# A change to a kernel

A Trainium2 kernel in raw Bass. Each change is traced through the code before it is run; then its result is given, and at the end why.

## The inputs

From the reference program:

~~~python
kernel_name = 'mk_gnn_resnorm_d1_gnn_r32_7b1ed2'
~~~

The reference program's inputs, by name, type and shape:

~~~text
x: float32 [50000, 160]
src: int32 [50000]
dst: int32 [50000]
edge_attr_16: float32 [50000, 16]
edge_attr_4: float32 [50000, 4]
node_vec1: float32 [50000, 1]
L0_gnn_Wfc1: float32 [16, 64]
L0_gnn_Wfc2: float32 [64, 192]
L0_gnn_Wsc0: float32 [64, 64]
L0_gnn_Wsc1: float32 [32, 32]
L0_gnn_Wl1_0: float32 [64, 64]
L0_gnn_Wl1_1: float32 [32, 32]
L0_gnn_Wl2_s: float32 [96, 64]
L0_gnn_Wl2_v: float32 [96, 32]
L0_gnn_Wa: float32 [96, 1]
~~~

## The kernel

This version passes the check below. Parts that the changes do not touch are left out, as marked.

~~~python
from contextlib import ExitStack
import concourse.bass as bass
from concourse import mybir
P = 128
F32 = mybir.dt.float32
I32 = mybir.dt.int32
ALU = mybir.AluOpType
ACT = mybir.ActivationFunctionType
AX_X = mybir.AxisListType.X
MUL0, MUL1 = 64, 32
VEC = 3 * MUL1
D = MUL0 + VEC
FC_IN, FC_H = 16, 64
HID = MUL0 + MUL1
BLOCK = 8
PAIRS = BLOCK // 2
GROUP = 4
RING = 4
# ... lines 19 to 44 stand in the diff
    NQ = T // 2
    NG = NP // (P * GROUP)
    NT = NP // P
    EP = T * P
    BASE = EP + WINDOW
    ROWS = NP + P
    FILL = max(f for f in range(1, 9) if ROWS // P % f == 0)
    CH = 4
    assert NB > 2 and NG // RING > 2 and NG % 2 == 0 and T <= 512 and NT < CH * P
    inv8, inv32 = MUL0 ** -0.5, MUL1 ** -0.5
    inv96 = HID ** -0.5
    inv_fc = FC_H ** -0.5
    rows = nc.dram_tensor("rows", [BASE + ROWS, AW], F32, kind="Internal").ap()
    starts_dram = nc.dram_tensor("starts_dram", [CH * P], F32, kind="Internal").ap()
    with ExitStack() as ctx:
        def sb(name, shape, dt=F32):
            return ctx.enter_context(nc.sbuf_tensor(name, shape, dt))
        def sem(name):
# ... lines 63 to 69 stand in the diff
        ones = sb("ones", [P, P])
        tile_base = sb("tile_base", [P, NT])
        srcs = sb("srcs", [P, T], I32)
        dsts_i = sb("dsts_i", [P, T], I32)
        dsts = sb("dsts", [P, T])
        shs = sb("shs", [P, T, 4])
# ... lines 76 to 81 stand in the diff
        seq = sb("seq", [P, 2, T], I32)
        greater = sb("greater", [P, T])
        wrong = sb("wrong", [P, 1])
        below = sb("below", [P, CH, T])
# ... lines 86 to 106 left out
        g_moved = sb("g_moved", [P, 1])
        g_row = sb("g_row", [P, 1], I32)
# ... lines 109 to 122 stand in the diff
        win = sb("win", [WP, RING, GROUP, 2, AW])
        xa0 = sb("xa0", [P, 2, GROUP, MUL0])
        xa1 = sb("xa1", [P, 2, GROUP, VEC])
        lab = sb("lab", [WP, 2, GROUP, 2])
        hot = sb("hot", [WP, 2, GROUP, 2, P])
        agg = sb("agg", [P, 2, GROUP, D])
        xt0 = sb("xt0", [P, 2, GROUP // 2, P])
        xt1 = sb("xt1", [VEC, 2, GROUP, P])
        pre = sb("pre", [P, 2, GROUP, D])
        res = sb("res", [P, RING, GROUP, D])
        fin = sb("fin", [P, RING, GROUP, D])
        cnt = sb("cnt", [P, 2, GROUP])
        rcnt = sb("rcnt", [P, 2, GROUP])
        ra = sb("ra", [P, 2, GROUP])
# ... lines 137 to 141 left out
        std = sb("std", [P, RING, GROUP])
        rstd = sb("rstd", [P, RING, GROUP])
# ... lines 144 to 155 stand in the diff
        agg_ps = [ps[:, n:n + 2, :].rearrange("p c (k e) -> p (c k) e", k=2) for n in (2, 6)]
        sc0_ps = ps[:, 4:6, 0:2 * MUL0]
        sc1_ps = ps[:, 4:6, 2 * MUL0:2 * D]
# ... lines 159 to 172 left out
        pads_out = sem("pads_out")
        dsts_ready = sem("dsts_ready")
# ... lines 175 to 180 stand in the diff
        at_tile_i_ready = sem("at_tile_i_ready")
        picked_in = sem("picked_in")
# ... lines 183 to 189 left out
        wrong_summed = sem("wrong_summed")
# ... lines 191 to 197 left out
        gathered = [sem(f"gathered{n}") for n in range(BLOCK)]
# ... lines 199 to 202 left out
        t_ready = sem("t_ready")
# ... lines 204 to 206 left out
        e_ready = sem("e_ready")
        e_out = sem("e_out")
        w_ready = sem("w_ready")
        mid_ready = sem("mid_ready")
        y_ready = sem("y_ready")
        zc_ready = sem("zc_ready")
        zb_ready = sem("zb_ready")
        label_ready = sem("label_ready")
        msg_ready = sem("msg_ready")
        messages_out = [sem(f"messages_out{h}") for h in range(2)]
# ... lines 217 to 255 left out
        def edge_steps(engine, step, between={}):
# ... lines 257 to 268 left out
        def alive(i, j, behind):
            return not isinstance(i, int) or 0 <= PAIRS * i + j - behind < NQ
        def has(i, j, behind):
            return not isinstance(i, int) or PAIRS * i + j - behind >= 0
        def done(i, j, behind=0):
            return PAIRS * i + (j - behind + 1)
# ... lines 275 to 292 left out
        def _(sp):
# ... lines 294 to 297 left out
            sp.dma_start(srcs[:], src_t).then_inc(srcs_in, 16)
            sp.dma_start(wt[:], weights).then_inc(weights_in, 16)
            sp.dma_start(ea_all[:, first[1]], ea_t[:, first[1]]).then_inc(weights_in, 16)
            sp.dma_start(sh_all[:, first[0]], sh_t[:, first[0]]).then_inc(tables_in, 16)
            sp.dma_start(dsts_i[:], dst_t).then_inc(tables_in, 16)
# ... lines 303 to 309 left out
            sp.wait_ge(gathered[BLOCK - 1], 16)
            sp.dma_start(sh_all[:, rest], sh_t[:, rest]).then_inc(rest_in, 16)
            for n in range(REST):
                part = slice((2 + (NB - 2) * n // REST) * P, (2 + (NB - 2) * (n + 1) // REST) * P)
                sp.dma_start(ea_all[:, part], ea_t[:, part]).then_inc(rest_in, 16)
# ... lines 315 to 317 left out
            def store_messages(i):
                for half in range(2):
                    sp.wait_ge(msg_ready, PAIRS * i + (2 * half + 2))
# ... lines 321 to 324 left out
                    ).then_inc(messages_out[half], 16)
            store_messages(0)
            sp.wait_ge(starts_ready, 1)
            with nc.allow_non_contiguous_dma("one number of each tile of nodes, once"):
                sp.dma_start(starts_dram.rearrange("(c p o) -> p c o", p=P, o=1),
                             starts[:].unsqueeze(2)).then_inc(starts_out, 16)
# ... lines 331 to 333 left out
            for b in range(RING):
                sp.dma_start(xin[:, b], tile_rows(table, 0, b)).then_inc(x_in[b], 16)
# ... lines 336 to 339 left out
            for half in range(2):
                sp.wait_ge(messages_out[half], 16 * NB)
            sp.wait_ge(pads_out, 16)
            with sp.If(is_general != 0):
# ... lines 344 to 353 left out
                def load_tile(t):
                    sp.dma_start(g_msg[:], rows[bass.ds(t * P, P), :]).then_inc(g_loaded, 16)
# ... lines 356 to 361 left out
                sp.wait_ge(g_added, 16 * T)
            def step(i, b):
                if group_alive(i, b, 0):
# ... lines 365 to 375 left out
                    if group_has(i, b, RING):
                        sp.wait_ge(pre_ready, groups(i, b, RING))
                        sp.wait_ge(ra_ready, groups(i, b, RING))
                        sp.dma_start(xin[:, b], tile_rows(table, i, b)).then_inc(x_in[b], 16)
# ... lines 380 to 388 left out
        def _(pool):
            nc.gpsimd.memset(ident[:], 0.0).then_inc(consts_set, 1)
            nc.gpsimd.memset(msg[:, :, CNT], 1.0).then_inc(consts_ready, 1)
            nc.gpsimd.memset(ones[:], 1.0).then_inc(consts_ready, 1)
# ... lines 393 to 398 left out
            def more_constants():
                for ap, pattern, base, mult in (
# ... lines 401 to 403 left out
                    nc.gpsimd.iota(ap[:].bitcast(I32), pattern=pattern, base=base,
                                   channel_multiplier=mult).then_inc(iotas_set, 1)
# ... lines 406 to 408 left out
                nc.gpsimd.memset(pads[:, :, LABEL], -1.0).then_inc(pads_ready, 1)
# ... lines 410 to 413 left out
            def step(i, j):
                if not alive(i, j, 0):
                    return
                if j % 2 == 0:
                    for n in range(4):
                        if has(i, j, PAIRS):
                            pool.wait_ge(gathered[2 * j + n], 16 * i)
                    nc.gpsimd.tensor_copy(src_now[:, 2 * j:2 * j + 4],
                                          srcs[:, bass.ds(i * BLOCK + 2 * j, 4)]
                                          ).then_inc(src_ready, 1)
                    pool.wait_ge(src_ready, 2 * i + (j // 2 + 1))
# ... lines 425 to 433 stand in the diff
                pool.wait_ge(at_tile_i_ready, 1)
                for c in range(CH):
                    pool.indirect_dma_start(
                        out=picked[:, c, :], out_offset=None,
                        in_=dst_rows.rearrange("(t p) -> t p", p=P),
                        in_offset=bass.IndirectOffsetOnAxis(ap=at_tile_i[:, c:c + 1], axis=0)
                    ).then_inc(picked_in, 16)
            edge_steps(pool, step, {(0, 1): more_constants, (1, 3): find_windows})
            pool.wait_ge(prepared, 1)
            with pool.If(pool.value_load(general_i[0:1, 0:1], min_val=0, max_val=1) != 0):
                with pool.Fori(0, T) as t:
# ... lines 445 to 447 left out
                    pool.indirect_dma_start(
                        out=rows, out_offset=bass.IndirectOffsetOnAxis(ap=g_row[:, 0:1], axis=0),
                        in_=g_sum[:], in_offset=None, compute_op=ALU.add).then_inc(g_added, 16)
            def step(i, b):
                b0, b3 = b % 2, (b - 3) % 2
                if group_alive(i, b, 0):
# ... lines 454 to 463 stand in the diff
                        pool.wait_ge(hot_ready, groups(i, b, 2))
                    nc.gpsimd.tensor_tensor(
                        lab[:, b0], win[:, b, :, :, LABEL],
                        tile_base[0:WP, bass.ds((RING * i + b) * GROUP, GROUP)].unsqueeze(2)
                        .broadcast_to([WP, GROUP, 2]), ALU.subtract).then_inc(lab_ready, 1)
                if group_alive(i, b, 3):
                    slot = (b - 3) % RING
# ... lines 471 to 474 left out
                    nc.gpsimd.tensor_tensor(res[:, slot], agg[:, b3], pre[:, b3], ALU.add
                                            ).then_inc(res_ready, 1)
            node_steps(pool, step)
        @block.tensor
        def _(pe):
# ... lines 480 to 482 left out
            def step(i, j):
                b0, b1, b2 = j % 2, (j - 1) % 2, (j - 2) % 2
                if alive(i, j, 0):
# ... lines 486 to 496 stand in the diff
                    nc.tensor.matmul(h_ps, wt[:, W_H + j * P:W_H + (j + 1) * P],
                                     eas[:, i, :] if isinstance(i, int)
                                     else eas[:, bass.ds(i, 1), :].squeeze(1),
                                     start=True, stop=True).then_inc(h_ready, 1)
                if alive(i, j, 1):
# ... lines 502 to 538 stand in the diff
            def wait_rest():
                pe.wait_ge(rest_in, 16 + 16 * REST)
            edge_steps(pe, step, {(0, 2): spread_heads, (1, 3): wait_rest})
            pe.wait_ge(prepared, 1)
            with pe.If(pe.value_load(general_i[0:1, 0:1], min_val=0, max_val=1) != 0):
                with pe.Fori(0, T) as t:
# ... lines 545 to 547 left out
            def step(i, b):
                if group_alive(i, b, 0):
# ... lines 550 to 556 left out
                    for k in range(GROUP):
                        last = nc.tensor.transpose(xt1_ps[:, k, :], xa1[:, b % 2, k, :],
                                                   ident[:])
                    last.then_inc(xt_ready, 1)
                if group_alive(i, b, 1):
                    b1 = (b - 1) % 2
# ... lines 563 to 565 left out
                    for k in range(GROUP):
                        for c in range(2):
                            last = nc.tensor.matmul(agg_ps[b1][:, k, 0:SW], hot[:, b1, k, c, :],
                                                    win[:, (b - 1) % RING, k, c, 0:SW],
                                                    start=c == 0, stop=c == 1)
                    last.then_inc(agg_done, 1)
                    pe.wait_ge(xt_out, groups(i, b, 1))
                    if group_has(i, b, 2):
# ... lines 574 to 584 stand in the diff
        @block.scalar
        def _(act):
            act.wait_ge(consts_ready, 4)
            nc.scalar.activation(std[:, 0, 0:1], eps[:], ACT.Silu).then_inc(table_ready, 1)
            def step(i, j):
                b0, b1, b2 = j % 2, (j - 1) % 2, (j - 2) % 2
                if alive(i, j, 0):
                    act.wait_ge(t_ready, done(i, j))
                    if has(i, j, 2):
                        act.wait_ge(e_ready, done(i, j, 2))
                    nc.scalar.activation(t_sb[:, b0].rearrange("p c e -> p (c e)"),
                                         t_ps.rearrange("p c e -> p (c e)"),
                                         ACT.Copy).then_inc(t_out, 1)
                    act.wait_ge(h_ready, done(i, j))
                    if has(i, j, 2):
                        act.wait_ge(w_ready, done(i, j, 2))
                    nc.scalar.activation(h_sb[:, b0, :], h_ps, ACT.Silu,
                                         scale=FC_IN ** -0.5).then_inc(h_out, 1)
                if alive(i, j, 1):
# ... lines 604 to 613 stand in the diff
                    nc.scalar.activation(z[:, b2, :, 0:1 + MUL0], y_ps[:, :, Y_C:YW],
                                         ACT.Copy).then_inc(zc_ready, 1)
            edge_steps(act, step)
            def step(i, b):
                b0, b1 = b % 2, (b - 1) % 2
                if group_alive(i, b, 5):
                    past = (b - 5) % RING
# ... lines 621 to 627 left out
                if group_alive(i, b, 0):
# ... lines 629 to 631 left out
                    nc.scalar.activation(xt0[:, b0].rearrange("p k e -> p (k e)"),
                                         xt0_ps.rearrange("p k e -> p (k e)"), ACT.Copy)
                    nc.scalar.activation(xt1[:, b0].rearrange("p k e -> p (k e)"),
                                         xt1_ps.rearrange("p k e -> p (k e)"),
                                         ACT.Copy).then_inc(xt_out, 1)
                if group_alive(i, b, 2):
# ... lines 638 to 640 left out
                    for k in range(GROUP):
                        last = nc.scalar.activation(agg[:, b0, k, :], agg_ps[b0][:, k, 1:1 + D],
                                                    ACT.Copy, scale=coef[:, b0, k:k + 1])
                    last.then_inc(agg_ready, 1)
                if group_alive(i, b, 5):
# ... lines 646 to 648 left out
                    for k in range(GROUP):
                        last = nc.scalar.activation(fin[:, past, k, :], res[:, past, k, :],
                                                    ACT.Identity, bias=shift[:, past, k:k + 1],
                                                    scale=rstd[:, past, k:k + 1])
                    last.then_inc(fin_ready, 1)
            node_steps(act, step)
# ... lines 655 to 680 stand in the diff
                    if has(i, j, PAIRS):
                        dve.wait_ge(msg_ready, done(i, j, PAIRS))
# ... lines 683 to 689 stand in the diff
                        dve.wait_ge(q_ready, done(i, j, 1))
# ... lines 691 to 716 stand in the diff
                    if has(i, j, 5):
# ... lines 718 to 737 stand in the diff
            def prepare_order():
                dve.wait_ge(order_in, 48)
                nc.vector.tensor_copy(heads[:], heads_i[:]).then_inc(heads_ready, 1)
# ... lines 741 to 743 left out
                for ap in (column, tile_base, bound, node_base, g_label, g_spare):
                    nc.vector.tensor_copy(ap[:], ap[:].bitcast(I32)).then_inc(iotas_ready, 1)
                dve.wait_ge(greater_ready, 1)
                nc.vector.tensor_reduce(wrong[:], greater[:], AX_X, ALU.add
# ... lines 748 to 757 stand in the diff
                                        ).then_inc(tiles_below_ready, 1)
                dve.wait_ge(tiles_below_ready, 1)
# ... lines 760 to 766 left out
            def prepare_starts():
                dve.wait_ge(rest_in, 16 + 16 * REST)
                dve.wait_ge(picked_in, 16 * CH)
                nc.vector.tensor_tensor(picked_below[:], picked[:],
                                        bound[:].unsqueeze(2).broadcast_to([P, CH, P]),
                                        ALU.is_lt).then_inc(picked_below_ready, 1)
                dve.wait_ge(picked_below_ready, 1)
                nc.vector.tensor_reduce(in_tile[:], picked_below[:], AX_X, ALU.add
                                        ).then_inc(in_tile_ready, 1)
                dve.wait_ge(in_tile_ready, 1)
                nc.vector.scalar_tensor_tensor(out=starts[:], in0=at_tile[:], scalar=float(P),
                                               in1=in_tile[:], op0=ALU.mult, op1=ALU.add
                                               ).then_inc(starts_ready, 1)
            def prepare_flag():
                dve.wait_ge(starts_in, 16)
                nc.vector.tensor_tensor(widths[:], start_row[:, 1:NT + 1], start_row[:, 0:NT],
                                        ALU.subtract).then_inc(widths_ready, 1)
                dve.wait_ge(widths_ready, 1)
# ... lines 785 to 793 stand in the diff
                nc.vector.tensor_scalar(general[:], general[:], 1.0, None, ALU.min
                                        ).then_inc(general_ready, 1)
# ... lines 796 to 800 left out
                nc.vector.scalar_tensor_tensor(out=start_i[:], in0=moved_start[:],
                                               scalar=general[:, 0:1],
                                               in1=start_row[:, 0:NT], op0=ALU.mult, op1=ALU.add
                                               ).then_inc(prepared, 1)
            edge_steps(dve, step, {(0, 1): prepare_order, (0, 3): prepare_tiles, (1, 0): clear,
                                   (1, 3): prepare_starts, NB: prepare_flag})
            dve.wait_ge(prepared, 1)
            with dve.If(dve.value_load(general_i[0:1, 0:1], min_val=0, max_val=1) != 0):
                dve.wait_ge(mask_ready, 1)
                dve.wait_ge(zeros_set, 2)
                with dve.Fori(0, T) as t:
# ... lines 812 to 824 left out
                    nc.vector.tensor_scalar(g_moved[:], g_moved[:], g_later[:, 0:1],
                                            float(BASE), ALU.mult, ALU.add
                                            ).then_inc(g_offset_ready, 1)
                    dve.wait_ge(g_offset_ready, t + 1)
                    nc.vector.tensor_tensor(g_row[:], g_moved[:], g_msg[:, LABEL:AW], ALU.add
# ... lines 830 to 832 left out
            def step(i, b):
                b0, past = b % 2, (b - 5) % RING
                if group_alive(i, b, 2):
                    slot = (b - 2) % RING
                    g = groups(i, b, 2)
                    dve.wait_ge(agg_done, g)
                    nc.vector.tensor_scalar(cnt[:, b0], agg_ps[b0][:, :, CNT], 1.0, None,
                                            ALU.max).then_inc(cnt_ready, 1)
# ... lines 841 to 851 stand in the diff
                    nc.vector.reciprocal(rcnt[:, b0], cnt[:, b0]).then_inc(rcnt_ready, 1)
                if group_alive(i, b, 4):
                    dve.wait_ge(res_ready, groups(i, b, 4))
                    if group_has(i, b, 4 + RING):
                        dve.wait_ge(mv_ready, groups(i, b, 4 + RING))
# ... lines 857 to 863 stand in the diff
                if group_alive(i, b, 2):
                    dve.wait_ge(ra_ready, g)
                    nc.vector.tensor_tensor(rr[:, b0], ra[:, b0], ra[:, b0],
                                            ALU.mult).then_inc(rr_ready, 1)
                if group_alive(i, b, 4):
                    nc.vector.bn_stats(stats[:, b, 2, :], res[:, b, 2, :])
                if group_alive(i, b, 2):
                    dve.wait_ge(rr_ready, g)
                    nc.vector.tensor_tensor(coef[:, b0], rr[:, b0], agg_ps[b0][:, :, GATE],
                                            ALU.mult).then_inc(coef_ready, 1)
# ... lines 874 to 876 left out
                if group_alive(i, b, 0):
# ... lines 878 to 880 left out
                    nc.vector.tensor_tensor(
# ... lines 882 to 884 left out
                        .broadcast_to([WP, 2 * GROUP, P]), ALU.is_equal).then_inc(hot_ready, 1)
# ... lines 886 to 890 left out
                if group_alive(i, b, 4):
                    dve.wait_ge(stats_ready, groups(i, b, 4))
                    dve.sem_inc(aggr_go, 1)
                    for k in range(GROUP):
                        last = nc.vector.bn_aggr(mv[:, b, k, :], stats[:, b, k, :])
                    last.then_inc(mv_ready, 1)
                if group_alive(i, b, 5):
                    dve.wait_ge(rstd_ready, groups(i, b, 5))
                    nc.vector.scalar_tensor_tensor(
                        out=shift[:, past], in0=mv[:, past, :, 0], scalar=-1.0,
                        in1=rstd[:, past], op0=ALU.mult, op1=ALU.mult
                    ).then_inc(shift_ready, 1)
            node_steps(dve, step)
def pack_weights(np, Wfc1, Wfc2, Wsc0, Wsc1, Wl1_0, Wl1_1, Wl2_s, Wl2_v, Wa):
    w = np.zeros((P, WC), np.float32)
    for pair in range(PAIRS):
        for s in range(2):
            row = (2 * pair + s) * FC_IN
            col = W_H + pair * P + s * FC_H
            w[row:row + FC_IN, col:col + FC_H] = Wfc1
# ... lines 911 to 933 stand in the diff
def kernel(x, src, dst, edge_attr_16, edge_attr_4, node_vec1, **weights):
    import numpy as np
    import concourse.bacc as bacc
    from concourse.bass_utils import run_bass_kernel_spmd
    x, src, dst, ea, sh, a = (np.asarray(v) for v in
                              (x, src, dst, edge_attr_16, edge_attr_4, node_vec1))
    named = {k.removeprefix("L0_gnn_"): np.asarray(v) for k, v in weights.items()}
    N, E = x.shape[0], src.shape[0]
    NP = (N // (2 * GROUP * P) + 1) * 2 * GROUP * P
    T = -(-E // (BLOCK * P)) * BLOCK
    EP = T * P
    def rows(v, n, fill=0):
        return np.concatenate([v, np.full((n - v.shape[0],) + v.shape[1:], fill, v.dtype)])
    def tiles(v):
        v = v.reshape(T // 4, P, 4, -1).transpose(1, 0, 2, 3)
# ... lines 949 to 955 stand in the diff
        "sh_t": tiles(rows(sh, EP)),
        "ea_t": np.ascontiguousarray(
            rows(ea, EP).reshape(T // BLOCK, 2, P, 4, FC_IN).transpose(1, 3, 4, 0, 2)
        ).reshape(P, T // BLOCK * P),
        "weights": pack_weights(np, **named),
# ... lines 961 to 964 left out
    out = nc.dram_tensor("out", (NP, D), F32, kind="ExternalOutput").ap()
    gnn_kernel(nc, *args, out)
    r = run_bass_kernel_spmd(nc, [arrays], core_ids=[0])
    return r.results[0]["out"][:N]
~~~

## The check

Each version is built for the chip and then run in the instruction-level simulator with its race detector on. The run must end, and the outputs must be finite and agree with the reference within bounds. A version can fail by a data race, a semaphore race, a deadlock, NaN or inf, wrong values, a read of memory that it has not written, or a refusal by the build. The simulator fills memory that was never written with NaN and refuses most reads of bytes that still belong to an earlier tile.

## Change 1, to the kernel above

~~~diff
--- before.py
+++ after.py
@@ -19,26 +19,33 @@
 REST = 6
 EPS = 1e-5
 XW = 1 + D
-QX = XW
-GW = XW + MUL1
+A_COL = MUL0
+X1_COL = MUL0 + 1
+G_X1 = MUL1, MUL1 + XW + X1_COL
+G_Q = 0, G_X1[1] + VEC
+G_A = G_X1[0] + VEC, MUL1 + XW + A_COL
+G_X0 = G_A[0] + 1
+G_ROW = MUL1, MUL1 + XW
+G_BLOCK = 0, G_X1[1]
+GW = 2 * G_Q[1]
 GATE, CNT, LABEL = 0, 1 + D, 2 + D
 SW = 2 + D
 AW = 3 + D
 WP = 96
 WINDOW = 2 * WP
-Y_C = 1 + D
+Y_A = MUL1
+Y_C = Y_A + 1 + D
 YW = Y_C + 1 + MUL0
 W_H = 0
 W_W = W_H + PAIRS * P
-W_E0 = W_W + 4 * P
+W_E0 = W_W + 2 * P
 W_E1 = W_E0 + P
-W_Y0 = W_E1 + P
-W_YB = W_Y0 + 2 * (1 + MUL0)
-W_Y1 = W_YB + 2 * MUL1
+W_YA = W_E1 + 2 * P
+W_Y1 = W_YA + MUL1 + 1 + MUL0
 W_S0 = W_Y1 + VEC + 1 + MUL0
 W_S1 = W_S0 + 2 * MUL0
 WC = W_S1 + VEC
-def gnn_kernel(nc, table, src_t, dst_t, dst_rows, sh_t, ea_t, weights, out):
+def gnn_kernel(nc, table, turned, src_t, dst_t, dst_rows, sh_t, ea_t, weights, out):
     NP = table.shape[0]
     T = src_t.shape[1]
     NB = T // BLOCK
@@ -63,7 +70,7 @@
             return ctx.enter_context(nc.semaphore(name))
         ps = ctx.enter_context(nc.psum_tensor("ps", [P, 8, 512], F32))
         wt = sb("wt", [P, WC])
-        wy = sb("wy", [P, W_S1 + VEC - W_Y0])
+        wy = sb("wy", [P, W_S1 + VEC - W_YA])
         ident = sb("ident", [P, P])
         later_mask = sb("later_mask", [P, P])
         column = sb("column", [P, P])
@@ -76,6 +83,8 @@
         eas = sb("eas", [P, NB, P])
         zeros = sb("zeros", [P, FILL, AW])
         pads = sb("pads", [WP, 2, AW])
+        heads_all = sb("heads_all", [P, 2, T // 2])
+        wrong_sum = sb("wrong_sum", [1, 1])
         heads_i = sb("heads_i", [1, T], I32)
         heads = sb("heads", [1, T])
         bound = sb("bound", [P, CH])
@@ -109,14 +118,13 @@
         g_sum = sb("g_sum", [P, AW])
         g_label = sb("g_label", [P, ROWS // P])
         src_now = sb("src_now", [P, BLOCK], I32)
-        gat = sb("gat", [P, BLOCK, GW])
+        gat = sb("gat", [P, PAIRS, GW])
         sha = sb("sha", [P, PAIRS, 2, 4])
-        x0 = sb("x0", [P, 2, 2, MUL0])
         qprod = sb("qprod", [P, 2, MUL1, 3])
         t_sb = sb("t_sb", [P, 2, 3, P])
         h_sb = sb("h_sb", [P, 2, P])
-        e_sb = sb("e_sb", [P, 2, 3, P])
-        mid = sb("mid", [P, 2, 4, P])
+        e_sb = sb("e_sb", [P, 2, 2, 2 * P])
+        mid = sb("mid", [P, 2, 2, 2 * P])
         z = sb("z", [P, 2, 2, 1 + D])
         msg = sb("msg", [P, BLOCK, AW])
         xin = sb("xin", [P, RING, GROUP, XW])
@@ -144,12 +152,11 @@
         shift = sb("shift", [P, RING, GROUP])
         t_ps = ps[:, 0, 0:3 * P].rearrange("p (c e) -> p c e", e=P)
         h_ps = ps[:, 1, 0:P]
-        e_ps = ps[:, 2, 0:3 * P].rearrange("p (c e) -> p c e", e=P)
-        w_ps = ps[:, 3, :].rearrange("p (c e) -> p c e", e=P)
-        y_ps = ps[:, 4, 0:2 * YW].rearrange("p (s w) -> p s w", s=2)
-        yb_ps = ps[:, 5, 0:2 * MUL1].rearrange("p (s w) -> p s w", s=2)
-        heads_ps = ps[:, 6, 0:T]
-        wrong_ps = ps[0:1, 7, 0:1]
+        e_ps = ps[:, 2:4, 0:2 * P]
+        w_ps = ps[:, 4:6, 0:2 * P]
+        y_ps = ps[:, 6:8, 0:YW]
+        heads_ps = ps[:, 4:6, 2 * P:2 * P + T // 2]
+        wrong_ps = ps[0:1, 4, 2 * P + T // 2:2 * P + T // 2 + 1]
         g_ps = ps[:, 7, 0:SW]
         xt0_ps = ps[:, 0, 0:GROUP // 2 * P].rearrange("p (k e) -> p k e", e=P)
         xt1_ps = ps[0:VEC, 1, :].rearrange("p (k e) -> p k e", k=GROUP)
@@ -175,6 +182,7 @@
         wy_ready = sem("wy_ready")
         heads_ready = sem("heads_ready")
         heads_spread = sem("heads_spread")
+        heads_out = sem("heads_out")
         below_ready = sem("below_ready")
         tiles_below_ready = sem("tiles_below_ready")
         at_tile_ready = sem("at_tile_ready")
@@ -425,9 +433,10 @@
                 if has(i, j, PAIRS):
                     pool.wait_ge(t_ready, done(i, j, PAIRS))
                 pool.sem_inc(gather_go, 1)
-                for n in (2 * j, 2 * j + 1):
+                for s, of in enumerate((turned, table)):
+                    n = 2 * j + s
                     pool.indirect_dma_start(
-                        out=gat[:, n, 0:XW], out_offset=None, in_=table,
+                        out=gat[:, j, G_ROW[s]:G_ROW[s] + XW], out_offset=None, in_=of,
                         in_offset=bass.IndirectOffsetOnAxis(ap=src_now[:, n:n + 1], axis=0)
                     ).then_inc(gathered[n], 16)
             def find_windows():
@@ -454,10 +463,10 @@
                     pool.wait_ge(x_in[b], 16 * (i + 1))
                     if group_has(i, b, 2):
                         pool.wait_ge(xt_ready, groups(i, b, 2))
-                    for xa, n, w in ((xa0, 1, MUL0), (xa1, 1 + MUL0, VEC)):
+                    for xa, n, w in ((xa0, 0, MUL0), (xa1, X1_COL, VEC)):
                         last = nc.gpsimd.tensor_tensor(
                             xa[:, b0], xin[:, b, :, n:n + w],
-                            xin[:, b, :, 0:1].broadcast_to([P, GROUP, w]), ALU.mult)
+                            xin[:, b, :, A_COL:X1_COL].broadcast_to([P, GROUP, w]), ALU.mult)
                     last.then_inc(xa_ready, 1)
                     pool.wait_ge(win_in[b], 16 * GROUP * (i + 1))
                     if group_has(i, b, 2):
@@ -486,11 +495,10 @@
                     if has(i, j, 1):
                         pe.wait_ge(t_out, done(i, j, 1))
                     pe.wait_ge(q_ready, done(i, j))
-                    nc.tensor.transpose(t_ps[:, 0, :],
-                                        x0[:, b0].rearrange("p s w -> p (s w)"), ident[:])
+                    nc.tensor.transpose(t_ps[:, 0, :], gat[:, j, G_X0:G_X0 + P], ident[:])
                     for s in range(2):
                         last = nc.tensor.transpose(t_ps[:, 1 + s, :],
-                                                   gat[:, 2 * j + s, 1 + MUL0:GW], ident[:])
+                                                   gat[:, j, G_BLOCK[s]:G_BLOCK[s] + P], ident[:])
                     last.then_inc(t_ready, 1)
                     if has(i, j, 1):
                         pe.wait_ge(h_out, done(i, j, 1))
@@ -502,37 +510,48 @@
                     pe.wait_ge(t_out, done(i, j, 1))
                     if has(i, j, 2):
                         pe.wait_ge(e_out, done(i, j, 2))
-                    nc.tensor.matmul(e_ps[:, 0, :], wt[:, W_E0:W_E0 + P], t_sb[:, b1, 0, :],
-                                     start=True, stop=True)
-                    nc.tensor.matmul(e_ps[:, 1:3, :].rearrange("p s e -> p (s e)"),
-                                     wt[:, W_E1:W_E1 + P],
-                                     t_sb[:, b1, 1:3, :].rearrange("p s e -> p (s e)"),
-                                     start=True, stop=True).then_inc(e_ready, 1)
+                    for s in range(2):
+                        half = slice(s * MUL0, (s + 1) * MUL0)
+                        nc.tensor.matmul(e_ps[:, s, 0:P], wt[half, W_E0:W_E0 + P],
+                                         t_sb[half, b1, 0, :], start=True, stop=True)
+                    for s in range(2):
+                        w = W_E1 + s * P
+                        last = nc.tensor.matmul(e_ps[:, s, P:2 * P], wt[:, w:w + P],
+                                                t_sb[:, b1, 1 + s, :], start=True, stop=True)
+                    last.then_inc(e_ready, 1)
                     pe.wait_ge(h_out, done(i, j, 1))
                     if has(i, j, 2):
                         pe.wait_ge(mid_ready, done(i, j, 2))
-                    for c in range(4):
+                    if isinstance(i, int) and (i, j) == (0, 3):
+                        pe.wait_ge(heads_out, 2)
+                    for c in range(2):
                         w = W_W + c * P
-                        last = nc.tensor.matmul(w_ps[:, c, :], wt[:, w:w + P], h_sb[:, b1, :],
-                                                start=True, stop=True)
+                        for s in range(2):
+                            half = slice(s * FC_H, (s + 1) * FC_H)
+                            last = nc.tensor.matmul(w_ps[:, s, c * P:(c + 1) * P],
+                                                    wt[half, w:w + P], h_sb[half, b1, :],
+                                                    start=True, stop=True)
                     last.then_inc(w_ready, 1)
                 if alive(i, j, 2):
                     pe.wait_ge(mid_ready, done(i, j, 2))
                     if has(i, j, 3):
                         pe.wait_ge(msg_ready, done(i, j, 3))
-                    nc.tensor.matmul(y_ps[:, :, 0:1 + MUL0], mid[:, b2, 0, :],
-                                     wy[:, 0:W_YB - W_Y0], start=True, stop=True)
-                    nc.tensor.matmul(yb_ps.rearrange("p s w -> p (s w)"), mid[:, b2, 1, :],
-                                     wy[:, W_YB - W_Y0:W_Y1 - W_Y0], start=True, stop=True)
                     for s in range(2):
-                        last = nc.tensor.matmul(y_ps[:, s, 1 + MUL0:YW], mid[:, b2, 2 + s, :],
-                                                wy[:, W_Y1 - W_Y0:W_S0 - W_Y0],
+                        nc.tensor.matmul(y_ps[:, s, 0:W_Y1 - W_YA], mid[:, b2, s, 0:P],
+                                         wy[:, 0:W_Y1 - W_YA], start=True, stop=True)
+                        last = nc.tensor.matmul(y_ps[:, s, W_Y1 - W_YA:YW],
+                                                mid[:, b2, s, P:2 * P],
+                                                wy[:, W_Y1 - W_YA:W_S0 - W_YA],
                                                 start=True, stop=True)
                     last.then_inc(y_ready, 1)
             def spread_heads():
                 pe.wait_ge(heads_ready, 1)
-                nc.tensor.matmul(heads_ps, ones[0:1, :], heads[:], start=True,
-                                 stop=True).then_inc(heads_spread, 1)
+                pe.wait_ge(mid_ready, 2)
+                for n in range(2):
+                    last = nc.tensor.matmul(heads_ps[:, n, :], ones[0:1, :],
+                                            heads[:, n * (T // 2):(n + 1) * (T // 2)],
+                                            start=True, stop=True)
+                last.then_inc(heads_spread, 1)
                 pe.wait_ge(wrong_ready, 1)
                 nc.tensor.matmul(wrong_ps, wrong[:], ones[:, 0:1], start=True,
                                  stop=True).then_inc(wrong_summed, 1)
@@ -574,11 +593,11 @@
                         pe.wait_ge(pre_ready, groups(i, b, 2))
                     for k in range(GROUP // 2):
                         nc.tensor.matmul(sc0_ps[:, k, :], xt0[:, b1, k, :],
-                                         wy[:, W_S0 - W_Y0:W_S1 - W_Y0], start=True, stop=True)
+                                         wy[:, W_S0 - W_YA:W_S1 - W_YA], start=True, stop=True)
                     for k in range(GROUP):
                         last = nc.tensor.matmul(
                             sc1_ps[:, k // 2, k % 2 * VEC:k % 2 * VEC + VEC], xt1[:, b1, k, :],
-                            wy[0:VEC, W_S1 - W_Y0:WC - W_Y0], start=True, stop=True)
+                            wy[0:VEC, W_S1 - W_YA:WC - W_YA], start=True, stop=True)
                     last.then_inc(sc_ready, 1)
             pe.wait_ge(msg_ready, NQ)
             node_steps(pe, step)
@@ -604,10 +623,16 @@
                     act.wait_ge(e_ready, done(i, j, 1))
                     if has(i, j, 3):
                         act.wait_ge(mid_ready, done(i, j, 3))
-                    nc.scalar.activation(e_sb[:, b1].rearrange("p c e -> p (c e)"),
-                                         e_ps.rearrange("p c e -> p (c e)"),
-                                         ACT.Copy).then_inc(e_out, 1)
+                    nc.scalar.activation(e_sb[:, b1], e_ps, ACT.Copy).then_inc(e_out, 1)
                 if alive(i, j, 2):
+                    i2, j2 = (i, j - 2) if j > 1 else (i - 1, j + 2)
+                    if has(i, j, 2 + PAIRS):
+                        act.wait_ge(messages_out[j2 // 2], 16 * (i2 + 0))
+                    else:
+                        act.wait_ge(dsts_ready, 1)
+                    nc.scalar.activation(msg[:, 2 * j2:2 * j2 + 2, LABEL],
+                                         dsts[:, bass.ds(i2 * BLOCK + 2 * j2, 2)],
+                                         ACT.Copy).then_inc(label_ready, 1)
                     act.wait_ge(y_ready, done(i, j, 2))
                     if has(i, j, 4):
                         act.wait_ge(msg_ready, done(i, j, 4))
@@ -655,26 +680,29 @@
         @block.vector
         def _(dve):
             dve.wait_ge(weights_in, 32)
-            nc.vector.tensor_scalar(wy[:, 0:W_Y1 - W_Y0], wt[:, W_Y0:W_Y1], inv_fc * inv8 * inv96,
+            nc.vector.tensor_scalar(wy[:, 0:W_Y1 - W_YA], wt[:, W_YA:W_Y1], inv_fc * inv8 * inv96,
                                     None, ALU.mult).then_inc(wy_ready, 1)
-            nc.vector.tensor_scalar(wy[0:VEC, W_Y1 - W_Y0:W_S0 - W_Y0], wt[0:VEC, W_Y1:W_S0],
+            nc.vector.tensor_scalar(wy[0:VEC, W_Y1 - W_YA:W_S0 - W_YA], wt[0:VEC, W_Y1:W_S0],
                                     inv_fc * inv32 * inv96, None, ALU.mult).then_inc(wy_ready, 1)
-            nc.vector.tensor_scalar(wy[VEC:P, W_Y1 - W_Y0:W_S0 - W_Y0], wt[VEC:P, W_Y1:W_S0],
+            nc.vector.tensor_scalar(wy[VEC:P, W_Y1 - W_YA:W_S0 - W_YA], wt[VEC:P, W_Y1:W_S0],
                                     inv_fc * inv32 * inv96 * 3 ** -0.5, None,
                                     ALU.mult).then_inc(wy_ready, 1)
-            nc.vector.tensor_scalar(wy[:, W_S0 - W_Y0:W_S1 - W_Y0], wt[:, W_S0:W_S1], inv8,
+            nc.vector.tensor_scalar(wy[:, W_S0 - W_YA:W_S1 - W_YA], wt[:, W_S0:W_S1], inv8,
                                     None, ALU.mult).then_inc(wy_ready, 1)
-            nc.vector.tensor_scalar(wy[:, W_S1 - W_Y0:WC - W_Y0], wt[:, W_S1:WC], inv32,
+            nc.vector.tensor_scalar(wy[:, W_S1 - W_YA:WC - W_YA], wt[:, W_S1:WC], inv32,
                                     None, ALU.mult).then_inc(wy_ready, 1)
             dve.wait_ge(tables_in, 32)
             nc.vector.tensor_copy(dsts[:], dsts_i[:]).then_inc(dsts_ready, 1)
             dve.wait_ge(consts_ready, 4)
             dve.wait_ge(dsts_ready, 1)
+            def of_pair(j, cols, n):
+                step = cols[1] - cols[0]
+                return gat[:, j, cols[0]:cols[0] + 2 * step].rearrange(
+                    "p (s w) -> p s w", s=2)[:, :, 0:n]
             def at(i, j):
                 return bass.ds(i * BLOCK + 2 * j, 2)
             def step(i, j):
                 b0, b1 = j % 2, (j - 1) % 2
-                i3 = i if j == 3 else i - 1
                 j3 = (j - 3) % PAIRS
                 n = 2 * j
                 if alive(i, j, 0):
@@ -683,7 +711,7 @@
                     for s in range(2):
                         dve.wait_ge(gathered[n + s], 16 * (i + 1))
                     nc.vector.tensor_tensor(sha[:, j], shs[:, at(i, j), :],
-                                            gat[:, n:n + 2, 0:1].broadcast_to([P, 2, 4]),
+                                            of_pair(j, G_A, 1).broadcast_to([P, 2, 4]),
                                             ALU.mult).then_inc(sha_ready, 1)
                 if alive(i, j, 0):
                     if has(i, j, 1):
@@ -691,26 +719,19 @@
                     dve.wait_ge(sha_ready, done(i, j))
                     nc.vector.tensor_tensor(
                         qprod[:],
-                        gat[:, n:n + 2, 1 + MUL0:XW].rearrange("p s (u m) -> p s u m", m=3),
+                        of_pair(j, G_X1, VEC).rearrange("p s (u m) -> p s u m", m=3),
                         sha[:, j, :, 1:4].unsqueeze(2).broadcast_to([P, 2, MUL1, 3]),
                         ALU.mult).then_inc(qprod_ready, 1)
                 if alive(i, j, 0):
-                    if has(i, j, 2):
-                        dve.wait_ge(t_ready, done(i, j, 2))
-                    nc.vector.tensor_copy(x0[:, b0], gat[:, n:n + 2, 1:1 + MUL0])
                     dve.wait_ge(qprod_ready, done(i, j))
-                    nc.vector.tensor_reduce(gat[:, n:n + 2, QX:GW], qprod[:], AX_X,
+                    nc.vector.tensor_reduce(of_pair(j, G_Q, MUL1), qprod[:], AX_X,
                                             ALU.add).then_inc(q_ready, 1)
                 if alive(i, j, 2):
                     dve.wait_ge(w_ready, done(i, j, 2))
                     dve.wait_ge(e_out, done(i, j, 2))
                     if has(i, j, 4):
                         dve.wait_ge(y_ready, done(i, j, 4))
-                    nc.vector.tensor_tensor(mid[:, b0, 0:2, :], w_ps[:, 0:2, :],
-                                            e_sb[:, b0, 0:1, :].broadcast_to([P, 2, P]),
-                                            ALU.mult)
-                    nc.vector.tensor_tensor(mid[:, b0, 2:4, :], w_ps[:, 2:4, :],
-                                            e_sb[:, b0, 1:3, :], ALU.mult
+                    nc.vector.tensor_tensor(mid[:, b0], w_ps, e_sb[:, b0], ALU.mult
                                             ).then_inc(mid_ready, 1)
                 if alive(i, j, 3):
                     dve.wait_ge(y_ready, done(i, j, 3))
@@ -718,20 +739,16 @@
                         dve.wait_ge(msg_ready, done(i, j, 5))
                     nc.vector.tensor_tensor(
                         z[:, b1, :, 1 + MUL0:].rearrange("p s (v m) -> p s v m", m=3),
-                        yb_ps.unsqueeze(3).broadcast_to([P, 2, MUL1, 3]),
+                        y_ps[:, :, 0:MUL1].unsqueeze(3).broadcast_to([P, 2, MUL1, 3]),
                         sha[:, j3, :, 1:4].unsqueeze(2).broadcast_to([P, 2, MUL1, 3]),
                         ALU.mult).then_inc(zb_ready, 1)
                 if alive(i, j, 3):
-                    if has(i, j, 3 + PAIRS):
-                        dve.wait_ge(messages_out[j3 // 2], 16 * (i3 + 0))
-                    nc.vector.tensor_copy(msg[:, 2 * j3:2 * j3 + 2, LABEL], dsts[:, at(i3, j3)]
-                                          ).then_inc(label_ready, 1)
-                if alive(i, j, 3):
+                    dve.wait_ge(label_ready, done(i, j, 3))
                     dve.wait_ge(zb_ready, done(i, j, 3))
                     dve.wait_ge(zc_ready, done(i, j, 3))
                     for s in range(2):
                         last = nc.vector.scalar_tensor_tensor(
-                            out=msg[:, 2 * j3 + s, 0:1 + D], in0=y_ps[:, s, 0:Y_C],
+                            out=msg[:, 2 * j3 + s, 0:1 + D], in0=y_ps[:, s, Y_A:Y_C],
                             scalar=sha[:, j3, s, 0:1], in1=z[:, b1, s, :],
                             op0=ALU.mult, op1=ALU.add)
                     last.then_inc(msg_ready, 1)
@@ -748,10 +765,15 @@
                                         ).then_inc(wrong_ready, 1)
             def prepare_tiles():
                 dve.wait_ge(heads_spread, 1)
+                dve.wait_ge(wrong_summed, 1)
+                nc.vector.tensor_copy(heads_all[:], heads_ps).then_inc(heads_out, 1)
+                nc.vector.tensor_copy(wrong_sum[:], wrong_ps).then_inc(heads_out, 1)
                 dve.wait_ge(iotas_ready, 6)
+                dve.wait_ge(heads_out, 2)
                 for c in range(CH):
-                    last = nc.vector.tensor_scalar(below[:, c, :], heads_ps, bound[:, c:c + 1],
-                                                   None, ALU.is_lt)
+                    last = nc.vector.tensor_scalar(below[:, c, :],
+                                                   heads_all[:].rearrange("p n t -> p (n t)"),
+                                                   bound[:, c:c + 1], None, ALU.is_lt)
                 last.then_inc(below_ready, 1)
                 dve.wait_ge(below_ready, 1)
                 nc.vector.tensor_reduce(tiles_below[:], below[:], AX_X, ALU.add
@@ -785,9 +807,8 @@
                 nc.vector.tensor_reduce(widest[:], widths[:], AX_X, ALU.max
                                         ).then_inc(widest_ready, 1)
                 dve.wait_ge(widest_ready, 1)
-                dve.wait_ge(wrong_summed, 1)
                 nc.vector.scalar_tensor_tensor(out=general[:], in0=widest[:],
-                                               scalar=float(WINDOW), in1=wrong_ps,
+                                               scalar=float(WINDOW), in1=wrong_sum[:],
                                                op0=ALU.is_gt, op1=ALU.add
                                                ).then_inc(over_ready, 1)
                 dve.wait_ge(over_ready, 1)
@@ -841,11 +862,11 @@
                     dve.wait_ge(sc_ready, g)
                     if group_has(i, b, 4):
                         dve.wait_ge(res_ready, groups(i, b, 4))
-                    for sc, n, w in ((sc0_ps, 0, MUL0), (sc1_ps, MUL0, VEC)):
+                    for sc, n, x, w in ((sc0_ps, 0, 0, MUL0), (sc1_ps, MUL0, X1_COL, VEC)):
                         last = nc.vector.tensor_tensor(
                             pre[:, b0, :, n:n + w].rearrange("p (c k) w -> p c k w", k=2),
                             sc.rearrange("p c (k w) -> p c k w", k=2),
-                            xin[:, slot, :, 1 + n:1 + n + w].rearrange(
+                            xin[:, slot, :, x:x + w].rearrange(
                                 "p (c k) w -> p c k w", k=2), ALU.add)
                     last.then_inc(pre_ready, 1)
                     dve.wait_ge(cnt_ready, g)
@@ -857,7 +878,7 @@
                     nc.vector.bn_stats(stats[:, b, 0, :], res[:, b, 0, :])
                 if group_alive(i, b, 2):
                     dve.wait_ge(rcnt_ready, g)
-                    nc.vector.tensor_tensor(ra[:, b0], rcnt[:, b0], xin[:, slot, :, 0],
+                    nc.vector.tensor_tensor(ra[:, b0], rcnt[:, b0], xin[:, slot, :, A_COL],
                                             ALU.mult).then_inc(ra_ready, 1)
                 if group_alive(i, b, 4):
                     nc.vector.bn_stats(stats[:, b, 1, :], res[:, b, 1, :])
@@ -911,23 +932,24 @@
     for s in range(2):
         half = slice(s * MUL0, (s + 1) * MUL0)
         rows = slice(s * FC_H, (s + 1) * FC_H)
-        for c in range(2):
-            col = W_W + c * P + s * MUL0
-            w[rows, col:col + MUL0] = Wfc2[:, c * MUL0:(c + 1) * MUL0]
-        col = W_W + (2 + s) * P
+        w[rows, W_W:W_W + P] = Wfc2[:, 0:P]
+        col = W_W + P
         for m in range(3):
             w[rows, col + m:col + VEC:3] = Wfc2[:, P:P + MUL1]
         w[rows, col + VEC:col + P] = Wfc2[:, P + MUL1:]
-        w[half, W_E0 + s * MUL0:W_E0 + (s + 1) * MUL0] = Wl1_0
+        for c in range(2):
+            w[half, W_E0 + c * MUL0:W_E0 + (c + 1) * MUL0] = Wl1_0
         w[half, W_S0 + s * MUL0:W_S0 + (s + 1) * MUL0] = Wsc0
-        w[half, W_Y0 + s * (1 + MUL0)] = Wa[:MUL0, 0]
-        w[half, W_Y0 + s * (1 + MUL0) + 1:W_Y0 + (s + 1) * (1 + MUL0)] = Wl2_s[:MUL0]
-        w[half, W_YB + s * MUL1:W_YB + (s + 1) * MUL1] = Wl2_v[:MUL0]
+    w[MUL0:P, W_YA:W_YA + MUL1] = Wl2_v[:MUL0]
+    w[0:MUL0, W_YA + MUL1] = Wa[:MUL0, 0]
+    w[0:MUL0, W_YA + MUL1 + 1:W_Y1] = Wl2_s[:MUL0]
     for m in range(3):
-        w[m:VEC:3, W_E1 + m:W_E1 + VEC:3] = Wl1_1
+        w[MUL1 + m:P:3, W_E1 + m:W_E1 + VEC:3] = Wl1_1
+        w[m:VEC:3, W_E1 + P + m:W_E1 + P + VEC:3] = Wl1_1
         w[m:VEC:3, W_Y1 + m:W_Y1 + VEC:3] = Wl2_v[MUL0:]
         w[m:VEC:3, W_S1 + m:W_S1 + VEC:3] = Wsc1
-    w[VEC:P, W_E1 + VEC:W_E1 + P] = Wl1_1
+    w[0:MUL1, W_E1 + VEC:W_E1 + P] = Wl1_1
+    w[VEC:P, W_E1 + P + VEC:W_E1 + 2 * P] = Wl1_1
     w[VEC:P, W_Y1 + VEC] = Wa[MUL0:, 0]
     w[VEC:P, W_Y1 + VEC + 1:W_S0] = Wl2_s[MUL0:]
     return w
@@ -949,7 +971,8 @@
         return np.ascontiguousarray(v).reshape(P, -1)
     dst_p = rows(dst, EP, NP - 1)
     arrays = {
-        "table": rows(np.concatenate([a, x], 1), NP),
+        "table": rows(np.concatenate([x[:, :MUL0], a, x[:, MUL0:]], 1), NP),
+        "turned": rows(np.concatenate([x[:, MUL0:], a, x[:, :MUL0]], 1), NP),
         "src_t": tiles(rows(src, EP)),
         "dst_t": tiles(dst_p),
         "dst_rows": rows(dst, EP + P, NP - 1),
~~~

### Trace

1. The diff, in order.
   - Constants: `G_X1=(32,258)`, `G_Q=(0,354)`, `G_A=(128,257)`, `G_X0=129`, `G_ROW=(32,193)`, `G_BLOCK=(0,258)`, `GW=708`, `Y_A=32`, `Y_C=193`, `YW=258`, and the weight columns. New input `turned`.
   - SBUF: `heads_all`, `wrong_sum`; `gat`, `e_sb`, `mid` reshaped; `x0` gone.
   - PSUM: e in banks 2-3, w in 4-5, y in 6-7; heads and wrong in 4-5 from column 256. New semaphore `heads_out`.
   - Pool: gathers by side, and `xa` columns. PE: transposes from `gat`, half-height matmuls, `spread_heads`.
   - ACT: one `e_sb` copy, and the label write moved in. DVE: `of_pair`, one `mid` product, `zb` from `y_ps`, the label wait, heads copied out, `A_COL`. Host: packing and `turned`.

2. Gathered rows. Slot j holds q0 at 0:32, the turned row at 32:193 (x1 32:128, a 128, x0 129:193), the table row at 193:354 (x0 193:257, a 257, x1 258:354), and q1 at 354:386. `of_pair` steps are 129 for a, 226 for x1 and 354 for q. Second starts are 257, 258 and 354, and the slices end at 386, 484 and 708. All fit in 708, and nothing past 386 is read. The `G_X0` transpose reads 129:257, both x0. Blocks 0:128 and 258:386 are q0|x1 and x1|q1. The layout closes.

3. Who orders `gat`? Pool waits `t_ready, done(i, j, PAIRS)` before regathering slot j. The DVE waits `gathered[n + s], 16 * (i + 1)` for both sides, then writes q and increments `q_ready`. PE waits `q_ready, done(i, j)`. The direct x0 transpose is therefore ordered after its gather through the DVE. The removed `t_ready` wait protected only `x0`, which no longer exists.

4. Weights. For s=0, t rows 0:32 are q and 32:128 are x1. The host fills `w[MUL1 + m:P:3, ...]` and `w[0:MUL1, W_E1 + VEC...]` to match, and the second block matches x1|q1. `W_E0` repeats `Wl1_0` in both column halves, so e0 lies on partitions 0:64 and 64:128. The w columns `Wfc2[:, 0:P]` give the two factors there. W_YA sends rows 64:128 to columns 0:32 (`Wl2_v`) and rows 0:64 to 32:97 (`Wa`, `Wl2_s`). The second matmul writes 97:258, 161 columns against 161 in `wy`. The message reads 32:193, 161 wide, and `z` takes 193:258, 65 wide. The values agree.

5. Do half-height matmuls of different row tiles meet in a bank? `e_ps[:, s, 0:P]` puts rows 0:64 in bank 2 and rows 64:128 in bank 3. The `w_ps` loops send s=0 always to bank 4 and s=1 always to bank 5. The Trainium skill's PSUM page names different row tiles writing one bank as the danger, and these loops keep them apart. Each matmul is a one-member group, so `start=True` clearing bits loses no sum. Closed.

6. Heads in banks 4-5. `spread_heads` waits `mid_ready, 2`. The DVE makes that in step (0,3) from w pair 1, which PE issues in step (0,2). If the hook runs after its step, PE proceeds and DVE `prepare_tiles` follows its own step (0,3). The `edge_steps` body is left out, but the explicit `(i, j) == (0, 3)` guard fits this order. The DVE copies both and raises `heads_out` to 2, and PE waits for 2 before w pair 2. DVE step (0,3) also needs `y_ready` 1, `label_ready` 1 and `zc_ready` 1. Those come from PE and ACT step (0,2), so there is no cycle. Columns end at 256+T/2, plus one for wrong; with T=392 they fit, and the boundary T=512 remains undecided. `wrong_sum` is written before `general` reads it.

7. Label on ACT. Pair 0 is at ACT step (0,2), on `dsts_ready`. Pair 3 is at (1,1): 4+1-6=-1, so the first-use branch applies. Pair 4 is at (1,2): i2=1, j2=0, wait `messages_out[0] >= 16`. That store needs `msg_ready` 2, which DVE issues in step (1,0). A middle trip (5,0) gives i2=4, j2=2 and waits 64 on half 1; the last pair, at (NB,1), has i2=NB-1. The DVE then waits `label_ready, done(i, j, 3)` before overwriting the slot, which carries ACT's store wait. There is one incrementing engine and no count mismatch.

8. Buffers. `e_sb` waits `mid_ready` three back. `mid` waits `y_ready` four back. PE rewrites `y_ps` after the preceding pair's `msg_ready`, and that message waited `zc_ready` and `zb_ready`. The merged `mid` product has one PSUM input, legal on VectorE. In the node part `A_COL`, `X1_COL` and `x:x + w` match the new table.

9. Who reads banks 6 and 7 once `y_ready` rises? ACT does `act.wait_ge(y_ready, done(i, j, 2))` and copies `y_ps[:, :, Y_C:YW]`, columns 193:258 of both banks. The DVE does `dve.wait_ge(y_ready, done(i, j, 3))` and reads `y_ps[:, :, 0:MUL1]` of the same two banks. Formerly the latter was `yb_ps` in bank 5 while ACT read bank 4.

10. Does an earlier wait order those reads? For pair 0, ACT reads in step (0,2) and the DVE in step (0,3). The DVE has waited `w_ready` 2 and `e_out` 2. ACT raises `e_out` 2 in step (0,2) before its `y_ps` copy, so it does not cover that copy. `w_ready` 2 depends on `h_out` 2, from ACT step (0,1). `zc_ready` 1 is waited only after `zb`, before the message. ACT's copy does not wait `zb_ready` either. A middle pair p has the same chain: ACT step p+2, DVE step p+3, `e_out` p+2 in count, still ahead of the copy.

11. Can they coincide? PE raises `w_ready` for pair p+1 just before the four y matmuls of pair p. During those the DVE works on `mid`, then goes to `zb`, while ACT starts its copy on `y_ready`. Nothing keeps them apart on all 128 partitions. The skill's PSUM page says two engines in one bank and quadrant collide even when both read, at disjoint columns too. Against this stands that no bytes are written, so a detector concerned only with writes would stay silent.

12. SBUF growth: `gat` adds 5152 bytes, `e_sb` 1024 and `heads_all` at most 2048; `x0` returns 1024 and the weights some more. The total cannot be formed from the printed lines.

13. Weighing. Values, slots and semaphore counts close. The one open access is `zb` against `zc` in banks 6 and 7, present for every pair and with no ordering wait. The forecast is a bank conflict, with a real chance of passing if read against read is not reported.

Verdict before the run: it fails with a data race (chance of passing: 46 in 100).

### Result

The version failed with a data race.

~~~text
PsumBankConflict: PSUM bank conflict (core 0): Activation READ(ps) and the earlier DVE READ(ps) both use PSUM bank 6, partitions 0-31, and nothing orders them: the earlier instruction is DVE instruction #30 and engine Activation is only synchronized with DVE instructions through #25.
Prior Instruction I-2440 : DVE TensorTensor wait:S[y_ready]>=1 out=[dt.float32@z_set+65:[[644, 128], [161, 2], [1, 96]]] in=[dt.float32@ps_set+3072:[[4096, 128], [512, 2], [1, 32], [0, 3]], dt.float32@sha_set+1:[[32, 128], [4, 2], [0, 32], [1, 3]]] op=AluOpType.mult  update:S[zb_ready]++1
Current Instruction I-1894 : ACT Activation wait:S[y_ready]>=1 out=[dt.float32@z_set:[[644, 128], [161, 2], [1, 65]]] in=[dt.float32@ps_set+3265:[[4096, 128], [512, 2], [1, 65]], 0, 1, 0] func=ActivationFunctionType.Copy  update:S[zc_ready]++1
~~~

## Trying a fix

Steps 9 to 11 found it. ACT I-1894 is the `zc` copy from `ps_set+3265`. DVE I-2440 is `zb` from `ps_set+3072`; both wait only `y_ready` 1 and share bank 6. The DVE's existing `zc_ready` wait must come before `zb`.

~~~diff
--- before.py
+++ after.py
@@ -736,4 +736,5 @@
                 if alive(i, j, 3):
                     dve.wait_ge(y_ready, done(i, j, 3))
+                    dve.wait_ge(zc_ready, done(i, j, 3))
                     if has(i, j, 5):
                         dve.wait_ge(msg_ready, done(i, j, 5))
@@ -746,5 +747,4 @@
                     dve.wait_ge(label_ready, done(i, j, 3))
                     dve.wait_ge(zb_ready, done(i, j, 3))
-                    dve.wait_ge(zc_ready, done(i, j, 3))
                     for s in range(2):
                         last = nc.vector.scalar_tensor_tensor(
~~~

Each `zb` now follows the same pair's ACT copy. The next copy needs the next `y_ready`, which PE raises after the `msg_ready` that follows `zb`. No cycle arises, because ACT waits for `msg_ready` two pairs back and never for `zb_ready`. The wait only moves within its step, so counts and space are unchanged. The remaining risk is a second fault hidden behind this one, such as the reordered heads work. Chance of passing: 86 in 100.

The patched version passed the check.

The pass confirms that the moved `zc_ready` wait orders `zb` behind ACT's copy and brings no deadlock at the checked size; the patched version was not run on a chip. It cures the fault. It gives up any overlap of `zb` with that copy, but adds no wait to the step, because the message after `zb` already needed `zc_ready`. The banks, layout and matmuls of the change stay.

## Why change 1 failed

The deciding rule comes from the Trainium skill's PSUM page: two engines on one bank and quadrant at once collide, reads against reads and disjoint columns included. Before the change separate banks protected these lines: `yb_ps` lay in bank 5 while ACT's copy read bank 4.

The page measured error 1004 and wrong read data for such overlaps, so on a chip the failing version would end with that error, and mostly with wrong data, when the reads coincide (not run for this kernel).

The trace in hindsight. The forecast was right. Steps 9 to 11 decided it and hold. The doubt in step 11, that a detector concerned only with writes would stay silent, is settled: the message reports READ against READ. Step 6 rested on the left-out body of `edge_steps` and left T=512 undecided; step 12 could form no space total. The build was evidently accepted, and the patched version keeps the same heads columns and buffers and passes, so neither doubt was a fault in the checked run.

To carry over. When a change makes two of TensorE, ScalarE and VectorE use the same PSUM bank in the same 32-partition quadrant, check that semaphore waits order their accesses against each other, reads against reads included. A shared producer wait and disjoint columns do not.
